# A change to a kernel

A Trainium2 kernel in raw Bass. Each change is traced through the code before it is run; then its result is given, and at the end why.

## The inputs

From the reference program:

~~~python
kernel_name = 'mk_adj_resnorm_d4_adj_r2_5aa681'
~~~

The reference program's inputs, by name, type and shape:

~~~text
x: float32 [16, 512, 128]
adj: float32 [16, 512, 512]
L0_gnn_weight: float32 [128, 128]
L0_gnn_bias: float32 [128]
L1_gnn_W1: float32 [5, 128, 256]
L1_gnn_b1: float32 [5, 256]
L1_gnn_W2: float32 [5, 256, 128]
L1_gnn_b2: float32 [5, 128]
L1_gnn_fusion_w: float32 [5]
L2_gnn_W_w: float32 [128, 128]
L2_gnn_W_b: float32 [128]
L2_gnn_a_w: float32 [256]
L2_gnn_a_b: float32 [1]
L3_gnn_w_se: float32 [3, 128]
L3_gnn_b_se: float32 [3]
L3_gnn_conv1_w: float32 [128, 128, 1]
L3_gnn_bn1_g: float32 [128]
L3_gnn_bn1_b: float32 [128]
L3_gnn_bn1_m: float32 [128]
L3_gnn_bn1_v: float32 [128]
L3_gnn_conv2_w: float32 [128, 128, 17]
L3_gnn_bn2_g: float32 [128]
L3_gnn_bn2_b: float32 [128]
L3_gnn_bn2_m: float32 [128]
L3_gnn_bn2_v: float32 [128]
L3_gnn_w_msg: float32 [128, 128]
L3_gnn_b_msg: float32 [128]
L3_gnn_w_ih: float32 [384, 256]
L3_gnn_b_ih: float32 [384]
L3_gnn_w_hh: float32 [384, 128]
L3_gnn_b_hh: float32 [384]
~~~

## The kernel

This version passes the check below. Parts that the changes do not touch are left out, as marked.

~~~python
import concourse.bass as bass
from concourse import mybir
from contextlib import ExitStack
B, N, D = 16, 512, 128
NC = N // 128
HID = 256
GROUPS = [[(0, 25)], [(0, 9)], [(0, 1), (9, 15)], [(6, 9), (12, 15)], [(3, 6), (9, 12)]]
NG = len(GROUPS)
NODES = 25
PT, PJ = 3, 5
NT = PT + 1
R = PJ * NODES
SUB = 15
NU = R + (NG - 1) * PJ * SUB
SPAN = [(g[0][0], g[-1][1]) for g in GROUPS]
TAPS = 17
PAD = TAPS // 2
EVEN, ODD = TAPS // 2 + 1, TAPS // 2
HALF = N // 2
# ... lines 20 to 25 left out
A1, A2, WB, G1, BB1, M1, V1, G2, BB2, M2, V2, BIH, BHH, HB = 0, 1, 2, 3, 4, 5, 6, 7, 8, 9, 10, 11, 14, 17
NROWS = HB + NG * HID // 128
# ... lines 28 to 31 left out
def network_kernel(nc, a, out):
# ... lines 33 to 36 left out
    X = mybir.AxisListType.X
    ctx = ExitStack()
    with ctx:
# ... lines 40 to 45 left out
        def f(ap):
            return ap.bitcast(f32)
# ... lines 48 to 50 left out
        bank = low + [pair[:, 0, :], pair[:, 1, :], ctx.enter_context(nc.psum_tensor("bank7", [128, 512], f32))]
# ... lines 52 to 55 left out
        AG_BANK = bank[5]
# ... lines 57 to 59 left out
        ident = sb("ident", [128, 128])
        ones = sb("ones", [128, 128])
# ... lines 62 to 71 left out
        msg_bias = sb("msg_bias", [64, NC, D], f32r)
        ones_r = sb("ones_r", [64, 128], f32r)
        cols = sb("cols", [128, NROWS])
        bn_scale = sb("bn_scale", [128, 2])
# ... lines 76 to 79 left out
        adj_nat = [sb(f"adj_nat{i}", [128, NC, N]) for i in range(2)]
        x_nat = [sb(f"x_nat{i}", [128, NC, D]) for i in range(2)]
# ... lines 82 to 86 left out
        x_hi = sb("x_hi", [128, NC, D], f32r)
        x_lo = sb("x_lo", [128, NC, D], f32r)
        x1 = sb("x1", [128, NC, D])
        x2 = sb("x2", [128, NC, D])
        y3 = sb("y3", [128, NC, D])
        agg_sb = sb("agg_sb", [128, N])
# ... lines 93 to 96 left out
        x3 = sb("x3", [128, NC, D])
        st = [sb(f"st{i}", [128, NC, 6]) for i in range(4)]
        mv = [sb(f"mv{i}", [128, NC, 2]) for i in range(4)]
        ve = [sb(f"ve{i}", [128, NC]) for i in range(4)]
        rs = [sb(f"rs{i}", [128, NC]) for i in range(4)]
        aT = [sb(f"aT{i}", [128, NC, N]) for i in range(2)]
        first = ExitStack()
# ... lines 104 to 112 stand in the diff
        nat_c2 = xt[0][:, :, :, :].rearrange("p j c d -> p (j c d)")[:, 0:D * TAPS].rearrange("p (i k) -> p i k", k=TAPS)
        nat_sum = xt[1][:, :, :, :].rearrange("p j c d -> p (j c d)")[:, 0:D * ODD].rearrange("p (i k) -> p i k", k=ODD)
        aPT = [early(f"aPT{i}", [128, NC, R]) for i in range(2)]
        TTs = early("TTs", [128, PT, R])
        xP = early("xP", [128, PT, D])
        x1P = early("x1P", [128, PT, D])
        A5 = early("A5", [128, NT, NG, R])
        U = A5[:, 0:PT].rearrange("p t g n -> p t (g n)")[:, :, 0:NU]
        nadjT = early("nadjT", [128, NT, NG, R])
        U0 = early("U0", [128, NG, NODES])
        hT0 = early("hT0", [128, 2 * NG, NODES])
        red0 = early("red0", [128, D])
        hw1 = early("hw1", [128, NG, HID])
        hw2 = early("hw2", [128, NG, 2, D])
# ... lines 127 to 132 left out
        nat_ww = early("nat_ww", [128, 2, 128])
        nat_w1 = early("nat_w1", [128, 128])
        nat_se = early("nat_se", [128, 128])
        nat_c1 = early("nat_c1", [128, 128])
        abc = early("abc", [128, 2, 128])
        msg_bias_f = early("msg_bias_f", [64, NC, D])
        vrows = early("vrows", [32, 128])
        fw = early("fw", [128, 4, NG])
# ... lines 141 to 143 left out
        deg = early("deg", [128, 4, NT * NG])
# ... lines 145 to 147 left out
        mvP = early("mvP", [128, PT, 2])
        veP = early("veP", [128, PT])
        rsP = early("rsP", [128, PT])
# ... lines 151 to 172 left out
        base = sb("base", [128, 2, HALF])
# ... lines 174 to 182 left out
        def hold(eng, s, count):
            if not (isinstance(count, int) and count <= 0):
                eng.wait_ge(s, count)
                eng.nop(nofuse=True)
# ... lines 187 to 206 left out
        def ch(c):
            return slice(c * 128, (c + 1) * 128)
        def bc(ap, n):
            return ap.unsqueeze(1).to_broadcast([ap.shape[0], n, ap.shape[-1]])
        def spread(ap, n):
            return ap.unsqueeze(2).to_broadcast([ap.shape[0], ap.shape[-1], n])
# ... lines 213 to 216 left out
        x_in, adj_in, f_in = sems("x_in", 2), sems("adj_in", 2), sems("f_in", 2)
        fused_out = sem("fused_out")
        pe_aT, ac_aT, dv_aTlo = sems("pe_aT", NC), sems("ac_aT", NC), sems("dv_aTlo", NC)
        ac_xhi, dv_xlo, po_xb = sem("ac_xhi"), sem("dv_xlo"), sem("po_xb")
        pe_agg1, ac_agg1, pe_out0, dv_y1 = sem("pe_agg1"), sem("ac_agg1"), sem("pe_out0"), sem("dv_y1")
        dv_st, dv_mv, dv_ve, po_rs = sems("dv_st", 4), sems("dv_mv", 4), sems("dv_ve", 4), sems("po_rs", 4)
# ... lines 223 to 227 left out
        pe_out2, dv_q0, dv_q1, dv_dq, dv_y3, dv_x3 = [sem(n) for n in (
            "pe_out2", "dv_q0", "dv_q1", "dv_dq", "dv_y3", "dv_x3")]
        before = []
        def ready(names):
# ... lines 232 to 239 stand in the diff
        q_wps, q_whi, q_wlo = ready("q_wps q_whi q_wlo")
        q_fuse, q_fe, q_own, q_x1c, q_nP, q_aThi = ready("q_fuse q_fe q_own q_x1c q_nP q_aThi")
        q_aP, q_aPT, q_TT, q_TTs, q_o = ready("q_aP q_aPT q_TT q_TTs q_o")
        q_xPb, q_rsP = ready("q_xPb q_rsP")
        q_A1, q_A5, q_dg1, q_dg2, q_dgz, q_dgp, q_dgi, q_B, q_BT, q_nT = ready("q_A1 q_A5 q_dg1 q_dg2 q_dgz q_dgp q_dgi q_B q_BT q_nT")
        q_U0, q_U0s, q_hid0, q_S0, q_S0s, q_o0 = ready("q_U0 q_U0s q_hid0 q_S0 q_S0s q_o0")
        q_U, q_Us, q_hid, q_hT, q_S2, q_S2s, q_o2, q_ob, q_fu = ready("q_U q_Us q_hid q_hT q_S2 q_S2s q_o2 q_ob q_fu")
        blocks = ([nat_w1[:, :], nat_ww[:, 1, :], nat_se[:, :]], [nat_se[:, :], nat_c1[:, :]]
                  + [nat_ih[:, g, h, :] for g in range(3) for h in range(2)] + [nat_hh[:, g, :] for g in range(3)]
# ... lines 249 to 255 stand in the diff
            if i < TAPS:
                return TAP + 2 * (i - EVEN) + 1
            return TAP + TAPS - 1 if i == TAPS + EVEN - 1 else SUMTAP + i - TAPS
        with nc.Block() as block:
            @block.sync
# ... lines 261 to 272 stand in the diff
                    sp.dma_start(xt[t][:, :, :, :].rearrange("p j c d -> p j (c d)"),
# ... lines 274 to 285 stand in the diff
                x_tile(1)
                x_tile(2)
                for j in range(PJ):
                    sp.dma_start(xP[NODES * j:NODES * (j + 1), :, :],
                                 a["x"][1:B].rearrange(five, j=PJ)[j, 0:NODES]).then_inc(q_xP, 16)
# ... lines 291 to 299 left out
                for row in (0, 32):
                    for c in range(NC):
                        sp.dma_start(msg_bias_f[row:row + 1, c, :], a["L3_gnn_b_msg"].unsqueeze(0)).then_inc(q_mbf, 16)
            @block.gpsimd
# ... lines 304 to 314 stand in the diff
                g.memset(msg_bias_f[:, :, :], 0.0).then_inc(q_zero, 1)
                pool.wait_ge(q_ident, 1)
                pool.wait_ge(q_zero, 2)
                g.tensor_copy(plainT[:, 0, D:D + 1], ident[:, 0:1]).then_inc(q_unit, 1)
# ... lines 319 to 340 left out
            def _(act):
# ... lines 342 to 351 left out
                def copy_rows(t):
                    act.wait_ge(q_aP, t + 1)
                    if t > 1:
                        act.wait_ge(q_TT, t - 1)
                    s.activation(aPT[t % 2][:, :, :], bank[4 if t == 0 else 7][:, 0:NC * R].rearrange(
# ... lines 357 to 363 stand in the diff
                def relu_hidden(gi):
                    for h in range(2):
# ... lines 366 to 368 left out
                        lo, hi = SPAN[gi]
# ... lines 370 to 378 left out
                def round_weights(k):
                    act.wait_ge(q_wps, k + 2)
                    w_bank = W_BANK[k + 1]
                    if k < 0:
                        s.activation(wseT[:, :], w_bank[:, 256:259], ACT.Identity)
                        s.activation(plainT[:, :, 0:D], w_bank[:, 0:256].rearrange("p (a b) -> p a b", a=2),
                                     ACT.Identity).then_inc(q_whi, 1)
                    else:
                        s.activation(w_hi[:, 4 * k:4 * k + 4, :], w_bank[:, :].rearrange("p (a b) -> p a b", a=4),
                                     ACT.Identity).then_inc(q_whi, 1)
                act.wait_ge(x_in[0], 16)
                s.activation(x_hi[:, :, :], x_nat[0][:, :, :], ACT.Identity).then_inc(ac_xhi, 1)
# ... lines 391 to 452 stand in the diff
            def _(dve):
                v = nc.vector
# ... lines 455 to 457 left out
                def degrees(rows_, lo, hi, k):
                    d = deg[0:rows_, :, lo:hi]
                    dve.wait_ge(q_A5, k)
                    v.tensor_scalar(d[:, 1], d[:, 3], 0.0, None, ALU.is_equal).then_inc(q_dg1, 1)
                    dve.wait_ge(q_dg1, k)
                    v.tensor_tensor(d[:, 0], d[:, 3], d[:, 1], ALU.add).then_inc(q_dg2, 1)
                    v.tensor_scalar(d[:, 1], d[:, 1], -1.0, 1.0, ALU.mult, ALU.add).then_inc(q_dgz, 1)
                def inverse_degrees(rows_, lo, hi, k):
                    dve.wait_ge(q_dgz, k)
                    dve.wait_ge(q_dgp, k)
# ... lines 468 to 473 stand in the diff
                                    spread(deg[0:R, 3, NG * t:NG * t + 4], R), ALU.mult).then_inc(q_nT, 1)
                def rest_of_weights(k):
                    if k >= 0:
                        dve.wait_ge(q_whi, k + 2)
                        v.tensor_tensor(w_lo[:, 4 * k:4 * k + 4, :], W_BANK[k + 1][:, :].rearrange("p (a b) -> p a b", a=4),
                                        f(w_hi[:, 4 * k:4 * k + 4, :]), ALU.subtract).then_inc(q_wlo, 1)
# ... lines 480 to 503 left out
                def dot(j, c):
                    return v.tensor_tensor_reduce(prod[:, j, c, :], x2[:, c, :], v12[:, j, :], 1.0, 0.0,
                                                  ALU.mult, ALU.add, ef[:, j, c:c + 1])
                v.memset(CM, 0.0).then_inc(q_mask, 1)
                dve.wait_ge(q_mask, 1)
                for gi, spans in enumerate(GROUPS):
# ... lines 510 to 546 stand in the diff
                                ALU.add).then_inc(dv_y1, 1)
                hold(dve, dv_y1, 1)
                first_statistics(0, lambda c: x1[:, c, :])
# ... lines 550 to 560 stand in the diff
                for c in range(1, NC):
# ... lines 562 to 571 stand in the diff
                v.tensor_scalar(fw[:, 1, :], fw[:, 0, :], fmx[:, 0:1], None, ALU.subtract).then_inc(q_fuse, 1)
                dve.wait_ge(q_hid0, 1)
                v.tensor_tensor(hT0[:, :, :], bank[4][:, 0:2 * NG * NODES].rearrange("p (g n) -> p g n", n=NODES),
                                spread(cols[:, HB:HB + 2 * NG], NODES), ALU.add).then_inc(q_own, 1)
                dve.wait_ge(q_own, 1)
                v.tensor_scalar(hT0[:, :, :], hT0[:, :, :], 0.0, None, ALU.max).then_inc(q_own, 2)
                dve.wait_ge(q_fe, 1)
                v.reduce_sum(fmx[:, 1:2], fw[:, 2, :], X).then_inc(q_fuse, 1)
                dve.wait_ge(q_fuse, 3)
                v.reciprocal(fmx[:, 2:3], fmx[:, 1:2]).then_inc(q_fuse, 1)
# ... lines 582 to 584 left out
                v.scalar_tensor_tensor(hb2[0:R, :, :], hb2[0:R, :, :], -1.0, spread(wm[0:R, :], D), ALU.mult,
                                       ALU.mult).then_inc(q_fuse, 1)
                dve.wait_ge(q_fuse, 6)
                v.reduce_sum(hsum[0:R, :], hb2[0:R, :, :].rearrange("p g d -> p d g"), X).then_inc(q_fuse, 1)
# ... lines 589 to 594 stand in the diff
                v.tensor_tensor(c12[:, 0:1], c12[:, 0:1], ab_col[:, :], ALU.add)
                hold(dve, dv_x1r, 1)
# ... lines 597 to 609 stand in the diff
                for gi in range(NG):
                    o = bank[4][0:NODES, ch(gi)] if gi < 4 else bank[6][0:NODES, 0:D]
# ... lines 612 to 619 left out
                v.tensor_tensor(x1[0:NODES, 0, :], red0[0:NODES, :], fused_in[0][:, :], ALU.add).then_inc(dv_fused, 1)
                hold(dve, dv_fused, 1)
                v.bn_stats(st[1][:, 0, :], x1[:, 0, :]).then_inc(dv_st[1], 1)
                hold(dve, dv_st[1], 1)
# ... lines 624 to 631 stand in the diff
                hold(dve, dv_x2, 1)
                dot(1, 0).then_inc(dv_f, 1)
                hold(dve, ac_pf, 1)
                v.tensor_copy(x_hi[:, :, 0], pef[:, 1, :]).then_inc(dv_pfh, 1)
                dve.wait_ge(dv_pfh, 1)
                v.tensor_tensor(x_lo[:, :, 0], pef[:, 1, :], f(x_hi[:, :, 0]), ALU.subtract).then_inc(dv_pf, 1)
                for c in range(NC):
# ... lines 639 to 647 stand in the diff
                v.tensor_tensor(bn_bias[:, :], cols[:, M1:M2 + 1:M2 - M1], bn_scale[:, :], ALU.mult).then_inc(q_bns, 1)
                dve.wait_ge(q_bns, 2)
                v.tensor_tensor(bn_bias[:, :], cols[:, BB1:BB2 + 1:BB2 - BB1], bn_bias[:, :], ALU.subtract)
                v.tensor_tensor(gate_bias[:, 0:2], cols[:, BIH:BIH + 2], cols[:, BHH:BHH + 2], ALU.add).then_inc(q_gb, 1)
                dve.wait_ge(q_gb, 1)
                v.tensor_scalar(gate_bias[:, 0:2], gate_bias[:, 0:2], 0.5, None, ALU.mult)
                v.tensor_scalar(gate_bias[:, 2:3], cols[:, BHH + 2:BHH + 3], 0.5, None, ALU.mult).then_inc(q_gb, 1)
# ... lines 655 to 667 stand in the diff
                                ALU.add).then_inc(q_nP, 1)
                hold(dve, q_nP, 1)
                for t in range(PT):
                    last = v.bn_stats(stP[0:R, t, :], x1P[0:R, t, :])
                last.then_inc(q_nP, 1)
                hold(dve, q_nP, 2)
                for t in range(PT):
                    last = v.bn_aggr(mvP[0:R, t, :], stP[0:R, t, :])
# ... lines 676 to 681 stand in the diff
                                pef[:, 0, :].rearrange("p (b c) -> p b c", b=2), ALU.mult).then_inc(dv_q0, 1)
# ... lines 683 to 687 left out
                for c in range(NC):
# ... lines 689 to 725 stand in the diff
            @block.tensor
            def _(pe):
# ... lines 728 to 734 stand in the diff
                    last.then_inc(q_aP, 1)
                def block_rows(t):
                    pe.wait_ge(q_B, t + 1)
                    if t == 0:
                        for gi in range(NG):
                            last = t_.transpose(bank[6][0:NODES, NODES * gi:NODES * (gi + 1)],
                                                A5[0:NODES, 0, gi, 0:NODES], ident[0:NODES, 0:NODES])
                    else:
                        for mc in (t - 1, 3):
                            pe.wait_ge(ac_aT[mc], 1)
                        for gi in range(NG):
                            o = bank[t - 1][0:R, R * gi:R * (gi + 1)] if gi < 4 else bank[3][0:R, R * (t - 1):R * t]
                            last = t_.transpose(o, A5[0:R, t, gi, :], ident[0:R, 0:R])
                    last.then_inc(q_BT, 1)
                def own_sums(t, graphs):
                    pe.wait_ge(q_aPT, t + 1)
# ... lines 751 to 758 stand in the diff
                    pe.wait_ge(q_TTs, t + 1)
                    return t_.matmul(bank[7][0:R, ch(t)], TTs[:, t, :], w0[:, :], start=True, stop=True)
                def hidden(gi):
                    pe.wait_ge(q_Us, PT)
                    lo, hi = SPAN[gi]
# ... lines 764 to 789 left out
                def transpose_weights(k):
                    for i, w in enumerate(blocks[0] if k < 0 else blocks[1][4 * k:4 * k + 4]):
                        last = t_.transpose(W_BANK[k + 1][:, ch(i)], w, ident[:, :])
                    last.then_inc(q_wps, 1)
                def transpose_second(mc):
                    if mc > 1:
                        pe.wait_ge(dv_aTlo[mc - 2], 2)
                    for c in range(NC):
                        last = t_.transpose(AT_BANK[mc % 2][:, ch(c)], adj_nat[1][:, c, ch(mc)], ident[:, :])
                    last.then_inc(pe_aT[mc], 1)
# ... lines 800 to 803 left out
                last.then_inc(q_mt, 1)
                pe.wait_ge(adj_in[0], 16)
                for mc in range(NC):
# ... lines 807 to 826 stand in the diff
                    last = t_.matmul(AG_BANK[:, ch(c)], agg_sb[:, ch(c)], w0[:, :], start=True, stop=True)
# ... lines 828 to 839 stand in the diff
                for j in range(2):
# ... lines 841 to 855 stand in the diff
                    o = bank[5][0:NODES, ch(gi)] if gi < 4 else bank[6][0:NODES, 0:D]
# ... lines 857 to 875 stand in the diff
                    pe.wait_ge(dv_xs[mc], 1)
# ... lines 877 to 907 stand in the diff
                for t in range(PT):
                    t_.matmul(bank[2 + t][:, 0:R], x1P[0:R, t, :], nadjT[0:R, t + 1, 0, :], start=True, stop=True)
# ... lines 910 to 926 stand in the diff
                pe.wait_ge(q_mb, 3)
                pe.wait_ge(q_wlo, NW // 4)
# ... lines 929 to 1468 left out
~~~

## The check

Each version is built for the chip and then run in the instruction-level simulator with its race detector on. The run must end, and the outputs must be finite and agree with the reference within bounds. A version can fail by a data race, a semaphore race, a deadlock, NaN or inf, wrong values, a read of memory that it has not written, or a refusal by the build. The simulator fills memory that was never written with NaN and refuses most reads of bytes that still belong to an earlier tile.

## Change 1, to the kernel above

~~~diff
--- before.py
+++ after.py
@@ -104,9 +104,11 @@
         def early(name, shape, dt=f32):
             return first.enter_context(nc.sbuf_tensor(name, shape, dt))
         flat1 = adj_nat[1][:, :, :].rearrange("p c m -> p (c m)")
-        A0 = flat1[:, 0:NT * R].rearrange("p (t n) -> p t n", t=NT)
-        CM = flat1[:, 512:512 + NG * R].rearrange("p (g n) -> p g n", g=NG)
-        GM = flat1[:, 1152:1152 + NG * R].rearrange("p (g n) -> p g n", g=NG)
+        CM = flat1[:, 0:NG * R].rearrange("p (g n) -> p g n", g=NG)
+        GM = flat1[:, 640:640 + NG * R].rearrange("p (g n) -> p g n", g=NG)
+        BD = flat1[:, 1280:1280 + R]
+        EY = flat1[:, 1408:1408 + NODES]
+        AB = flat1[:, 1440:1440 + NT * NODES].rearrange("p (t n) -> p t n", t=NT)
         adjP = aT[1][:, 0:PT, :]
         S0, tmp0 = prod[:, 0], prod[:, 1]
         xt = [early(f"xt{i}", [128, PJ, NC, D]) for i in range(PT)]
@@ -232,8 +234,8 @@
             made = [nc.alloc_semaphore(name=name) for name in names.split()]
             before.extend(made)
             return made
-        q_zero, q_ident, q_mask, q_mt, q_gm, q_unit = ready("q_zero q_ident q_mask q_mt q_gm q_unit")
-        q_cst, q_cst2, q_row, q_blk, q_adjP, q_xP, q_h, q_ww, q_wt, q_wc2, q_mbf = ready("q_cst q_cst2 q_row q_blk q_adjP q_xP q_h q_ww q_wt q_wc2 q_mbf")
+        q_zero, q_ident, q_bd, q_mask, q_mt, q_gm, q_unit = ready("q_zero q_ident q_bd q_mask q_mt q_gm q_unit")
+        q_cst, q_cst2, q_row, q_adjP, q_xP, q_h, q_ww, q_wt, q_wc2, q_mbf = ready("q_cst q_cst2 q_row q_adjP q_xP q_h q_ww q_wt q_wc2 q_mbf")
         q_xr = ready("q_xr0 q_xr1 q_xr2")
         q_cols, q_colsb, q_bnv, q_bnr, q_bns, q_sc1, q_sc2, q_sum = ready("q_cols q_colsb q_bnv q_bnr q_bns q_sc1 q_sc2 q_sum")
         q_abc, q_v, q_vsb, q_c12, q_gb, q_mb = ready("q_abc q_v q_vsb q_c12 q_gb q_mb")
@@ -249,7 +251,8 @@
                   + [nat_c2[:, :, k] for k in range(TAPS)] + [nat_sum[:, :, k] for k in range(ODD)])
         W_BANK = [bank[i] for i in (4, 1, 4, 6, 5, 0, 1, 6, 5, 0)]
         TT_BANK = [bank[4], bank[7], bank[0]]
-        LATE = [[4], [5], [6, 7], [8], []]
+        LATE = [[2], [3], [4, 5], [6, 7], [8]]
+        LATE_AT = [[2], [3], [], [], []]
         def tapblk(i):
             if i < EVEN:
                 return TAP + 2 * i
@@ -261,12 +264,7 @@
             def _(sp):
                 sp.dma_start(x_nat[0][:, :, :], x_v[0]).then_inc(x_in[0], 16)
                 sp.dma_start(adj_nat[0][:, :, :], adj_v[0]).then_inc(adj_in[0], 16)
-                sp.wait_ge(q_zero, 1)
                 rows = a["adj"][1:B].rearrange("(t j) n m -> j n t m", j=PJ)
-                sp.dma_start(A0[0:NODES, 0, 0:NODES], a["adj"][0, 0:NODES, 0:NODES]).then_inc(q_blk, 16)
-                for j in range(PJ):
-                    sp.dma_start(A0[NODES * j:NODES * (j + 1), 1:NT, NODES * j:NODES * (j + 1)],
-                                 rows[j, 0:NODES, :, 0:NODES]).then_inc(q_blk, 16)
                 for j in range(PJ):
                     sp.dma_start(adjP[NODES * j:NODES * (j + 1), :, :], rows[j, 0:NODES]).then_inc(q_adjP, 16)
                 def x_tile(t):
@@ -274,12 +272,13 @@
                                  a["x"][1 + PJ * t:1 + PJ * (t + 1)].rearrange("j (p c) d -> p j (c d)", p=128)).then_inc(q_xr[t], 16)
                 x_tile(0)
                 sp.dma_start(hw1[:, :, :], a["L1_gnn_W1"].rearrange("g i h -> i g h")).then_inc(q_h, 16)
-                sp.dma_start(hw2[:, :, :, :], a["L1_gnn_W2"].rearrange("g (h p) o -> p g h o", h=2)).then_inc(q_h, 16)
                 for dst, src in ((fw[:, 0, :], a["L1_gnn_fusion_w"].partition_broadcast(128)),
                                  (hb2[:, :, :], a["L1_gnn_b2"].partition_broadcast(128)),
                                  (ab_col[:, :], a["L2_gnn_a_b"].partition_broadcast(128)),
                                  (se_bias[:, :], a["L3_gnn_b_se"].partition_broadcast(128))):
                     sp.dma_start(dst, src).then_inc(q_cst2, 16)
+                sp.dma_start(hw2[:, :, :, :], a["L1_gnn_W2"].rearrange("g (h p) o -> p g h o", h=2)).then_inc(q_h, 16)
+                sp.wait_ge(q_zero, 1)
                 sp.dma_start(nat_ww[:, 0, :], a["L2_gnn_W_w"]).then_inc(q_ww, 16)
                 sp.dma_start(nat_ww[:, 1, :], a["L3_gnn_w_msg"]).then_inc(q_ww, 16)
                 sp.dma_start(nat_se[0:3, :], a["L3_gnn_w_se"]).then_inc(q_ww, 16)
@@ -304,11 +303,17 @@
             def _(pool):
                 g = nc.gpsimd
                 g.memset(ident[:, :], 0.0)
-                g.memset(nat_se[:, :], 0.0)
-                g.memset(A0, 0.0).then_inc(q_zero, 1)
+                g.memset(BD, 1.0)
+                g.memset(nat_se[:, :], 0.0).then_inc(q_zero, 1)
                 pool.wait_ge(q_zero, 1)
                 g.affine_select(out=ident[:, :], in_=ident[:, :], compare_op=ALU.not_equal, fill=1.0, base=0,
                                 pattern=[[-1, 128]], channel_multiplier=1).then_inc(q_ident, 1)
+                BD3 = BD[0:R].rearrange("p (j n) -> p j n", j=PJ)
+                g.affine_select(out=BD3, in_=BD3, compare_op=ALU.is_ge, fill=0.0, base=0,
+                                pattern=[[-NODES, PJ], [0, NODES]], channel_multiplier=1).then_inc(q_bd, 1)
+                pool.wait_ge(q_bd, 1)
+                g.affine_select(out=BD3, in_=BD3, compare_op=ALU.is_ge, fill=0.0, base=NODES - 1,
+                                pattern=[[NODES, PJ], [0, NODES]], channel_multiplier=-1).then_inc(q_bd, 1)
                 for tile_, value in ((neg_half[:, :], -0.5), (ones[:, :], 1.0), (f(ones_r[:, :]), 1.0), (c1[:, :, :], 0.0),
                                      (plainT[:, 0, D:DX], 0.0), (f(G[:, :, :, :]), 0.0)):
                     g.memset(tile_, value)
@@ -357,7 +362,10 @@
                         "p (c r) -> p c r", c=NC), ACT.Identity).then_inc(q_aPT, 1)
                 def copy_sums(t):
                     act.wait_ge(q_TT, t + 1)
-                    s.activation(TTs[:, t, :], TT_BANK[t][:, 0:R], ACT.Identity).then_inc(q_TTs, 1)
+                    s.activation(TTs[:, t, 0:R - NODES].rearrange("p (j n) -> p j n", n=NODES),
+                                 TT_BANK[t][:, 0:(PJ - 1) * R].rearrange("p (j n) -> p j n", n=R)[:, :, 0:NODES], ACT.Identity)
+                    s.activation(TTs[:, t, R - NODES:R], TT_BANK[t][:, (PJ - 1) * R - NODES:(PJ - 1) * R], ACT.Identity
+                                 ).then_inc(q_TTs, 1)
                 def copy_u(t):
                     act.wait_ge(q_U, t + 1)
                     s.activation(U[:, t, :], bank[2 + t][:, 0:NU], ACT.Identity).then_inc(q_Us, 1)
@@ -391,62 +399,60 @@
                 for mc in range(NC):
                     act.wait_ge(pe_aT[mc], 1)
                     s.activation(aT_hi[:, mc, :], bank[mc][:, :], ACT.Identity).then_inc(q_aThi, 1)
+                act.wait_ge(q_cols, 1)
+                s.activation(cols[:, :], bank[7][:, 0:NROWS], ACT.Identity).then_inc(q_colsb, 1)
+                act.wait_ge(pe_agg1, 1)
+                s.activation(agg_sb[:, :], AG_BANK[:, :], ACT.Identity).then_inc(ac_agg1, 1)
                 copy_rows(0)
                 copy_rows(1)
-                act.wait_ge(pe_agg1, 1)
-                s.activation(agg_sb[:, :], AG_BANK[:, :], ACT.Identity).then_inc(ac_agg1, 1)
-                act.wait_ge(q_cols, 1)
-                s.activation(cols[:, :], bank[7][:, 0:NROWS], ACT.Identity).then_inc(q_colsb, 1)
-                for mc in range(NC):
+                for mc in (2, 0, 1, 3):
                     act.wait_ge(dv_aTlo[mc], 1)
                     s.activation(aT[0][:, mc, :], bank[mc][:, :], ACT.Identity).then_inc(ac_aT[mc], 1)
-                copy_rows(2)
                 act.wait_ge(q_U0, 1)
                 s.activation(U0[:, :, :], bank[6][:, 0:R].rearrange("p (g n) -> p g n", g=NG), ACT.Identity).then_inc(q_U0s, 1)
                 copy_sums(0)
+                copy_rows(2)
+                act.wait_ge(q_fuse, 2)
+                s.activation(fw[:, 2, :], fw[:, 1, :], ACT.Exp).then_inc(q_fe, 1)
                 act.wait_ge(q_v, 1)
                 s.activation(v12[:, :, :], bank[7][:, 128:384].rearrange("p (a b) -> p a b", a=2),
                              ACT.Identity).then_inc(q_vsb, 1)
-                act.wait_ge(q_fuse, 2)
-                s.activation(fw[:, 2, :], fw[:, 1, :], ACT.Exp).then_inc(q_fe, 1)
                 act.wait_ge(q_S0, 1)
                 s.activation(S0[0:NODES, 0:4, :], bank[5][0:NODES, :].rearrange("p (g d) -> p g d", g=4), ACT.Identity)
                 s.activation(S0[0:NODES, 4, :], bank[6][0:NODES, 0:D], ACT.Identity).then_inc(q_S0s, 1)
+                copy_sums(1)
+                round_weights(-1)
                 act.wait_ge(dv_f, 1)
                 s.activation(pef[:, 1, :], ef[:, 1, :], ACT.Exp, bias=c12[:, 1:2]).then_inc(ac_pf, 1)
                 hold(act, ac_pf, 1)
                 for c in range(NC):
                     s.activation(x_hi[:, c, 1:D], x2[:, c, 1:D], ACT.Identity, scale=pef[:, 1, c:c + 1]).then_inc(ac_xs[c], 1)
-                copy_sums(1)
-                round_weights(-1)
+                copy_sums(2)
                 act.wait_ge(dv_e, 1)
                 s.activation(pef[:, 0, :], ef[:, 0, :], ACT.Exp, bias=c12[:, 0:1]).then_inc(ac_pe, 1)
                 act.wait_ge(pe_agg2, 1)
                 s.activation(agg_sb[:, :], AG_BANK[:, :], ACT.Identity).then_inc(ac_agg2, 1)
+                round_weights(0)
                 act.wait_ge(x_in[1], 16)
                 s.activation(x_hi[:, :, :], x_nat[1][:, :, :], ACT.Identity).then_inc(ac_xhi, 1)
-                copy_sums(2)
-                round_weights(0)
                 round_weights(1)
-                act.wait_ge(q_mbf, 16 * 2 * NC)
-                s.activation(msg_bias[:, :, :], msg_bias_f[:, :, :], ACT.Identity).then_inc(q_mb, 1)
                 def split_second(mc):
                     act.wait_ge(pe_aT[mc], 2)
                     s.activation(aT_hi[:, mc, :], AT_BANK[mc % 2][:, :], ACT.Identity)
                     s.activation(aT[1][:, mc, :], AT_BANK[mc % 2][:, :], ACT.Identity).then_inc(ac_aT[mc], 1)
                 split_second(0)
-                round_weights(2)
-                round_weights(3)
-                split_second(1)
                 for t in range(PT):
                     copy_u(t)
                 relu_hidden(0)
-                split_second(2)
-                split_second(3)
+                split_second(1)
+                act.wait_ge(q_mbf, 16 * 2 * NC)
+                s.activation(msg_bias[:, :, :], msg_bias_f[:, :, :], ACT.Identity).then_inc(q_mb, 1)
                 for gi in range(NG):
                     copy_s2(gi)
                     if gi + 1 < NG:
                         relu_hidden(gi + 1)
+                    for mc in LATE_AT[gi]:
+                        split_second(mc)
                     for k in LATE[gi]:
                         round_weights(k)
             @block.vector
@@ -468,6 +474,13 @@
                     v.tensor_tensor(deg[0:rows_, 3, lo:hi], deg[0:rows_, 2, lo:hi], deg[0:rows_, 1, lo:hi],
                                     ALU.mult).then_inc(q_dgi, 1)
                     dve.wait_ge(q_dgi, k)
+                def mask_blocks(t):
+                    for gi in range(NG):
+                        last = v.tensor_tensor_reduce(A5[0:R, t, gi, :].rearrange("p (j n) -> p j n", j=PJ),
+                                                      bc(AB[0:R, t, :], PJ),
+                                                      GM[0:R, gi, :].rearrange("p (j n) -> p j n", j=PJ), 1.0, 0.0,
+                                                      ALU.mult, ALU.add, deg[0:R, 3, NG * t + gi:NG * t + gi + 1])
+                    return last
                 def scale_columns(t):
                     dve.wait_ge(q_BT, t + 1)
                     v.tensor_tensor(nadjT[0:R, t, 0:4, :], bank[t - 1][0:R, 0:4 * R].rearrange("p (a b) -> p a b", a=4),
@@ -510,37 +523,40 @@
                     for lo, hi in spans:
                         last = v.memset(CM[:, gi, :].rearrange("p (j n) -> p j n", n=NODES)[:, :, lo:hi], 1.0)
                 last.then_inc(q_mask, 1)
+                dve.wait_ge(q_ident, 1)
+                v.reduce_sum(EY[0:R], ident[0:R, 0:R].rearrange("p (j n) -> p n j", n=NODES), X).then_inc(q_A1, 1)
                 dve.wait_ge(q_zero, 2)
                 v.memset(f(G[:, :, 0, 11:13]), 1.0)
                 v.memset(f(G[:, :, 1, 9:11]), 1.0)
                 dve.wait_ge(q_mt, 1)
                 v.tensor_tensor(GM[0:R, 0:4, :], bank[5][0:R, 0:4 * R].rearrange("p (a b) -> p a b", a=4), CM[0:R, 0:4, :], ALU.mult)
-                v.tensor_tensor(GM[0:R, 4, :], bank[6][0:R, 0:R], CM[0:R, 4, :], ALU.mult)
+                v.tensor_tensor(GM[0:R, 4, :], bank[6][0:R, 0:R], CM[0:R, 4, :], ALU.mult).then_inc(q_gm, 1)
                 v.tensor_copy(rm[0:R, 0:4], bank[5][0:R, 0:3 * R + 1:R])
                 v.tensor_copy(rm[0:R, 4:5], bank[6][0:R, 0:1]).then_inc(q_gm, 1)
+                dve.wait_ge(q_bd, 2)
+                dve.wait_ge(q_gm, 1)
+                v.tensor_tensor(GM[0:R, :, :], GM[0:R, :, :], bc(BD[0:R], NG), ALU.mult).then_inc(q_gm, 1)
                 dve.wait_ge(ac_xhi, 1)
                 v.tensor_tensor(x_lo[:, :, :], x_nat[0][:, :, :], f(x_hi[:, :, :]), ALU.subtract).then_inc(dv_xlo, 1)
                 for mc in range(NC):
                     rest_of_adjacency(mc)
-                dve.wait_ge(q_blk, 16 * (PJ + 1))
-                dve.wait_ge(q_gm, 1)
-                dve.wait_ge(q_ident, 1)
-                v.tensor_tensor(A0[0:R], A0[0:R], bc(ident[0:R, 0:R], NT), ALU.add).then_inc(q_A1, 1)
-                hold(dve, q_A1, 1)
+                dve.wait_ge(adj_in[0], 16)
+                dve.wait_ge(q_gm, 3)
+                v.tensor_tensor(AB[0:NODES, 0, :], adj_nat[0][0:NODES, 0, 0:NODES], ident[0:NODES, 0:NODES], ALU.add
+                                ).then_inc(q_A1, 1)
+                hold(dve, q_A1, 2)
                 for gi in range(NG):
-                    last = v.tensor_tensor_reduce(A5[0:NODES, 0, gi, 0:NODES], A0[0:NODES, 0, 0:NODES], GM[0:NODES, gi, 0:NODES],
+                    last = v.tensor_tensor_reduce(A5[0:NODES, 0, gi, 0:NODES], AB[0:NODES, 0, :], GM[0:NODES, gi, 0:NODES],
                                                   1.0, 0.0, ALU.mult, ALU.add, deg[0:NODES, 3, gi:gi + 1])
                 last.then_inc(q_A5, 1)
                 degrees(NODES, 0, NG, 1)
-                for t in range(1, NT):
-                    for gi in range(NG):
-                        last = v.tensor_tensor_reduce(A5[0:R, t, gi, :], A0[0:R, t, :], GM[0:R, gi, :], 1.0, 0.0,
-                                                      ALU.mult, ALU.add, deg[0:R, 3, NG * t + gi:NG * t + gi + 1])
-                last.then_inc(q_A5, 1)
+                dve.wait_ge(q_adjP, 16 * PJ)
+                v.tensor_tensor(AB[0:R, 1:NT, :], adjP[0:R, :, 0:NODES], bc(EY[0:R], PT), ALU.add).then_inc(q_A1, 1)
+                hold(dve, q_A1, 3)
+                mask_blocks(1)
                 inverse_degrees(NODES, 0, NG, 1)
                 v.tensor_tensor(A5[0:NODES, 0, :, 0:NODES], A5[0:NODES, 0, :, 0:NODES],
                                 spread(deg[0:NODES, 3, 0:NG], NODES), ALU.mult).then_inc(q_B, 1)
-                degrees(R, NG, NT * NG, 2)
                 dve.wait_ge(pe_out0, 1)
                 dve.wait_ge(po_xb, 1)
                 v.tensor_tensor(x1[:, :, :], AG_BANK[:, :].rearrange("p (c d) -> p c d", c=NC), x1[:, :, :],
@@ -550,11 +566,7 @@
                 dve.wait_ge(q_BT, 1)
                 v.tensor_tensor(nadjT[0:NODES, 0, :, 0:NODES], bank[6][0:NODES, 0:R].rearrange("p (g n) -> p g n", g=NG),
                                 spread(deg[0:NODES, 3, 0:NG], NODES), ALU.mult).then_inc(q_nT, 1)
-                dve.wait_ge(q_colsb, 1)
-                dve.nop(nofuse=True)
-                for j in range(2):
-                    last = v.tensor_scalar(abc[:, j, :], ones[:, :], cols[:, A1 + j:A1 + j + 1], None, ALU.mult)
-                last.then_inc(q_abc, 1)
+                mask_blocks(2)
                 hold(dve, po_rs[0], 1)
                 v.tensor_scalar(x1[:, 0, :], x1[:, 0, :], mv[0][:, 0, 0:1], rs[0][:, 0:1], ALU.subtract,
                                 ALU.mult).then_inc(dv_x1, 1)
@@ -562,10 +574,14 @@
                     last = v.tensor_scalar(x2[:, c, :], x1[:, c, :], mv[0][:, c, 0:1], rs[0][:, c:c + 1],
                                            ALU.subtract, ALU.mult)
                 last.then_inc(dv_x1r, 1)
+                mask_blocks(3).then_inc(q_A5, 1)
+                degrees(R, NG, NT * NG, 2)
+                dve.wait_ge(q_colsb, 1)
+                dve.nop(nofuse=True)
                 v.tensor_scalar(bn_bias[:, :], cols[:, V1:V2 + 1:V2 - V1], EPS, None, ALU.add).then_inc(q_bnv, 1)
-                inverse_degrees(R, NG, NT * NG, 2)
-                for t in range(1, NT):
-                    v.tensor_tensor(A5[0:R, t], A5[0:R, t], spread(deg[0:R, 3, NG * t:NG * (t + 1)], R), ALU.mult).then_inc(q_B, 1)
+                for j in range(2):
+                    last = v.tensor_scalar(abc[:, j, :], ones[:, :], cols[:, A1 + j:A1 + j + 1], None, ALU.mult)
+                last.then_inc(q_abc, 1)
                 dve.wait_ge(q_cst2, 16 * 4)
                 v.reduce_max(fmx[:, 0:1], fw[:, 0, :], X).then_inc(q_fuse, 1)
                 dve.wait_ge(q_fuse, 1)
@@ -589,6 +605,9 @@
                 dve.wait_ge(q_fuse, 7)
                 dve.wait_ge(dv_x1, 1)
                 v.tensor_tensor(fused_in[0][:, :], x1[0:NODES, 0, :], hsum[0:NODES, :], ALU.subtract).then_inc(q_x1c, 1)
+                inverse_degrees(R, NG, NT * NG, 2)
+                for t in range(1, NT):
+                    v.tensor_tensor(A5[0:R, t], A5[0:R, t], spread(deg[0:R, 3, NG * t:NG * (t + 1)], R), ALU.mult).then_inc(q_B, 1)
                 dve.wait_ge(q_vsb, 1)
                 v.tensor_copy(c12[:, :], bank[7][:, 384:386]).then_inc(q_c12, 1)
                 dve.wait_ge(q_c12, 1)
@@ -597,13 +616,6 @@
                 for c in range(1, NC):
                     last = dot(1, c)
                 last.then_inc(q_own, 1)
-                dve.wait_ge(q_ww, 16 * 3)
-                dve.nop(nofuse=True)
-                v.tensor_scalar(nat_w1[:, 1:D], nat_ww[:, 0, 1:D], nat_ww[:, 0, 0:1], None, ALU.subtract)
-                v.tensor_copy(nat_w1[:, 0:1], cols[:, WB:WB + 1]).then_inc(q_sc1, 1)
-                scale_columns(1)
-                scale_columns(2)
-                scale_columns(3)
                 dve.wait_ge(q_own, 4)
                 dve.wait_ge(q_o0, 1)
                 dve.nop(nofuse=True)
@@ -624,8 +636,7 @@
                 v.bn_aggr(mv[1][:, 0, :], st[1][:, 0, :]).then_inc(dv_mv[1], 1)
                 hold(dve, dv_mv[1], 1)
                 v.tensor_scalar(ve[1][:, 0:1], mv[1][:, 0, 1:2], EPS, None, ALU.add).then_inc(dv_ve[1], 1)
-                v.tensor_tensor(nadjT[0:R, 1:NT, 4, :], bank[3][0:R, 0:PT * R].rearrange("p (a b) -> p a b", a=PT),
-                                spread(deg[0:R, 3, NG + 4:NT * NG:NG], R), ALU.mult).then_inc(q_nT, 1)
+                scale_columns(1)
                 hold(dve, po_rs[1], 1)
                 v.tensor_scalar(x2[:, 0, :], x1[:, 0, :], mv[1][:, 0, 0:1], rs[1][:, 0:1], ALU.subtract,
                                 ALU.mult).then_inc(dv_x2, 1)
@@ -639,9 +650,17 @@
                     hold(dve, ac_xs[c], 1)
                     v.scalar_tensor_tensor(x_lo[:, c, 1:D], x2[:, c, 1:D], pef[:, 1, c:c + 1], f(x_hi[:, c, 1:D]),
                                            ALU.mult, ALU.subtract).then_inc(dv_xs[c], 1)
+                dve.wait_ge(q_ww, 16 * 3)
+                dve.nop(nofuse=True)
+                v.tensor_scalar(nat_w1[:, 1:D], nat_ww[:, 0, 1:D], nat_ww[:, 0, 0:1], None, ALU.subtract)
+                v.tensor_copy(nat_w1[:, 0:1], cols[:, WB:WB + 1]).then_inc(q_sc1, 1)
                 for c in range(NC):
                     last = dot(0, c)
                 last.then_inc(dv_e, 1)
+                scale_columns(2)
+                scale_columns(3)
+                v.tensor_tensor(nadjT[0:R, 1:NT, 4, :], bank[3][0:R, 0:PT * R].rearrange("p (a b) -> p a b", a=PT),
+                                spread(deg[0:R, 3, NG + 4:NT * NG:NG], R), ALU.mult).then_inc(q_nT, 1)
                 dve.wait_ge(q_bnr, 1)
                 v.tensor_tensor(bn_scale[:, :], bn_scale[:, :], cols[:, G1:G2 + 1:G2 - G1], ALU.mult).then_inc(q_bns, 1)
                 dve.wait_ge(q_bns, 1)
@@ -655,13 +674,6 @@
                 dve.wait_ge(q_wt, 16 * 3)
                 dve.nop(nofuse=True)
                 v.tensor_scalar(nat_c1[:, :], nat_c1[:, :], bn_scale[:, 0:1], None, ALU.mult).then_inc(q_sc1, 1)
-                dve.wait_ge(q_bns, 2)
-                dve.wait_ge(q_wc2, 16)
-                dve.nop(nofuse=True)
-                v.tensor_scalar(nat_c2, nat_c2, bn_scale[:, 1:2], None, ALU.mult).then_inc(q_sc2, 1)
-                dve.wait_ge(q_sc2, 1)
-                dve.wait_ge(q_TT, 2)
-                v.tensor_tensor(nat_sum, nat_c2[:, :, 0:TAPS - 1:2], nat_c2[:, :, 1:TAPS:2], ALU.add).then_inc(q_sum, 1)
                 dve.wait_ge(q_o, 1)
                 dve.wait_ge(q_xPb, 1)
                 v.tensor_tensor(x1P[0:R, :, :], bank[7][0:R, 0:PT * D].rearrange("p (t d) -> p t d", t=PT), xP[0:R, :, :],
@@ -676,6 +688,13 @@
                 last.then_inc(q_nP, 1)
                 hold(dve, q_nP, 3)
                 v.tensor_scalar(veP[0:R, :], mvP[0:R, :, 1], EPS, None, ALU.add).then_inc(q_nP, 1)
+                rest_of_weights(0)
+                rest_of_weights(1)
+                hold(dve, q_rsP, 1)
+                for t in range(PT):
+                    last = v.tensor_scalar(x1P[0:R, t, :], x1P[0:R, t, :], mvP[0:R, t, 0:1], rsP[0:R, t:t + 1], ALU.subtract,
+                                           ALU.mult)
+                last.then_inc(q_nP, 1)
                 hold(dve, pe_out2, 1)
                 hold(dve, ac_pe, 1)
                 v.tensor_tensor(dq[:, 0, :].rearrange("p (b c) -> p b c", b=2), OUT2[:, :, :, D],
@@ -689,37 +708,35 @@
                     last = v.scalar_tensor_tensor(y3[:, c, :], OUT2[:, c // 2, c % 2, 0:D], dq[:, 2, c:c + 1],
                                                   x2[:, c, :], ALU.mult, ALU.add)
                 last.then_inc(dv_y3, 1)
+                dve.wait_ge(q_bns, 2)
+                dve.wait_ge(q_wc2, 16)
+                dve.nop(nofuse=True)
+                v.tensor_scalar(nat_c2, nat_c2, bn_scale[:, 1:2], None, ALU.mult).then_inc(q_sc2, 1)
+                dve.wait_ge(q_sc2, 1)
+                dve.wait_ge(q_TT, 2)
+                v.tensor_tensor(nat_sum, nat_c2[:, :, 0:TAPS - 1:2], nat_c2[:, :, 1:TAPS:2], ALU.add).then_inc(q_sum, 1)
                 hold(dve, dv_y3, 1)
                 first_statistics(2, lambda c: y3[:, c, :])
-                rest_of_weights(0)
-                rest_of_weights(1)
-                hold(dve, q_rsP, 1)
-                for t in range(PT):
-                    last = v.tensor_scalar(x1P[0:R, t, :], x1P[0:R, t, :], mvP[0:R, t, 0:1], rsP[0:R, t:t + 1], ALU.subtract,
-                                           ALU.mult)
-                last.then_inc(q_nP, 1)
-                hold(dve, po_rs[2], 1)
-                for c in range(NC):
-                    last = v.tensor_scalar(x3[:, c, :], y3[:, c, :], mv[2][:, c, 0:1], rs[2][:, c:c + 1], ALU.subtract, ALU.mult)
-                last.then_inc(dv_x3, 1)
-                rest_of_weights(2)
-                rest_of_weights(3)
-                dve.wait_ge(ac_xhi, 2)
-                v.tensor_tensor(x_lo[:, :, :], x_nat[1][:, :, :], f(x_hi[:, :, :]), ALU.subtract).then_inc(dv_xlo, 1)
                 def rest_of_second(mc):
                     dve.wait_ge(ac_aT[mc], 2)
                     v.tensor_tensor(aT_lo[:, mc, :], AT_BANK[mc % 2][:, :], f(aT_hi[:, mc, :]), ALU.subtract
                                     ).then_inc(dv_aTlo[mc], 1)
                 rest_of_second(0)
                 rest_of_second(1)
-                rest_of_second(2)
-                rest_of_second(3)
+                hold(dve, po_rs[2], 1)
+                for c in range(NC):
+                    last = v.tensor_scalar(x3[:, c, :], y3[:, c, :], mv[2][:, c, 0:1], rs[2][:, c:c + 1], ALU.subtract, ALU.mult)
+                last.then_inc(dv_x3, 1)
+                dve.wait_ge(ac_xhi, 2)
+                v.tensor_tensor(x_lo[:, :, :], x_nat[1][:, :, :], f(x_hi[:, :, :]), ALU.subtract).then_inc(dv_xlo, 1)
                 dve.wait_ge(q_mb, 1)
                 v.tensor_tensor(msg_bias_f[32:64, :, :], msg_bias_f[32:64, :, :], f(msg_bias[32:64, :, :]), ALU.subtract
                                 ).then_inc(q_mb, 1)
                 dve.wait_ge(q_mb, 2)
                 v.tensor_copy(msg_bias[32:64, :, :], msg_bias_f[32:64, :, :]).then_inc(q_mb, 1)
                 for gi in range(NG):
+                    for mc in LATE_AT[gi]:
+                        rest_of_second(mc)
                     for k in LATE[gi]:
                         rest_of_weights(k)
                     add_group(gi)
@@ -728,7 +745,7 @@
                 t_ = nc.tensor
                 def transpose_rows(t):
                     if t > 1:
-                        pe.wait_ge(q_colsb, 1)
+                        pe.wait_ge(q_aPT, t)
                     o = bank[4 if t == 0 else 7]
                     for mc in range(NC):
                         last = t_.transpose(o[:, R * mc:R * (mc + 1)], adjP[0:R, t, mc:N:NC], ident[0:R, 0:R])
@@ -751,8 +768,9 @@
                     pe.wait_ge(q_xr[t], 16)
                     for j in graphs:
                         for mc in range(NC):
-                            last = t_.matmul(TT_BANK[t][:, NODES * j:NODES * (j + 1)], xt[t][:, j, mc, :],
-                                             aPT[t % 2][:, mc, NODES * j:NODES * (j + 1)], start=(mc == 0), stop=(mc == NC - 1))
+                            lo = 0 if j < PJ - 1 else NODES
+                            last = t_.matmul(TT_BANK[t][:, 100 * j:100 * (j + 1)], xt[t][:, j, mc, :],
+                                             aPT[t % 2][:, mc, lo:lo + 100], start=(mc == 0), stop=(mc == NC - 1))
                     if PJ - 1 in graphs:
                         last.then_inc(q_TT, 1)
                 def own_outputs(t):
@@ -807,20 +825,20 @@
                     for c in range(NC):
                         last = t_.transpose(bank[mc][:, ch(c)], adj_nat[0][:, c, ch(mc)], ident[:, :])
                     last.then_inc(pe_aT[mc], 1)
-                pe.wait_ge(q_adjP, 16 * PJ)
-                transpose_rows(0)
-                transpose_rows(1)
+                pe.wait_ge(q_row, 16 * 13)
+                pe.wait_ge(q_gm, 2)
+                t_.transpose(bank[7][:, 0:NROWS], vrows[0:NROWS, :], ident[0:NROWS, 0:NROWS]).then_inc(q_cols, 1)
                 pe.wait_ge(ac_xhi, 1)
                 pe.wait_ge(dv_xlo, 1)
-                pe.wait_ge(q_gm, 1)
                 for mc in range(NC):
                     pe.wait_ge(dv_aTlo[mc], 1)
                     last = three(pe, AG_BANK[:, :], x_hi[:, mc, :], x_lo[:, mc, :], aT_hi[:, mc, :], aT_lo[:, mc, :],
                                  mc == 0, mc == NC - 1)
                 last.then_inc(pe_agg1, 1)
-                pe.wait_ge(q_row, 16 * 13)
-                pe.wait_ge(q_aPT, 2)
-                t_.transpose(bank[7][:, 0:NROWS], vrows[0:NROWS, :], ident[0:NROWS, 0:NROWS]).then_inc(q_cols, 1)
+                pe.wait_ge(q_adjP, 16 * PJ)
+                pe.wait_ge(q_colsb, 1)
+                transpose_rows(0)
+                transpose_rows(1)
                 pe.wait_ge(ac_agg1, 1)
                 pe.wait_ge(q_cst, 16 * 2)
                 for c in range(NC):
@@ -828,12 +846,19 @@
                 last.then_inc(pe_out0, 1)
                 block_rows(0)
                 transpose_rows(2)
-                own_sums(0, (0, 1, 2))
+                own_sums(0, (0, 1, 2, 3))
                 pe.wait_ge(dv_x1, 1)
                 pe.wait_ge(q_nT, 1)
                 t_.matmul(bank[6][:, 0:R].rearrange("p (g n) -> p g n", g=NG), x1[0:NODES, 0, :], nadjT[0:NODES, 0, :, 0:NODES],
                           start=True, stop=True).then_inc(q_U0, 1)
-                own_sums(0, (3, 4))
+                own_sums(0, (4,))
+                pe.wait_ge(q_U0s, 1)
+                pe.wait_ge(q_h, 16 * 2)
+                pe.wait_ge(ac_aT[2], 1)
+                for i in range(2 * NG):
+                    last = t_.matmul(bank[2][:, NODES * i:NODES * (i + 1)], hw1[:, i // 2, ch(i % 2)], U0[:, i // 2, :],
+                                     start=True, stop=True)
+                last.then_inc(q_hid0, 1)
                 pe.wait_ge(q_abc, 1)
                 pe.wait_ge(q_aPT, 3)
                 pe.wait_ge(q_ww, 16 * 3)
@@ -841,15 +866,6 @@
                     t_.matmul(bank[7][:, ch(1 + j)], abc[:, j, :], nat_ww[:, 0, :], start=True, stop=True)
                     last = t_.matmul(bank[7][:, 384 + j:385 + j], abc[:, j, :], cols[:, WB:WB + 1], start=True, stop=True)
                 last.then_inc(q_v, 1)
-                pe.wait_ge(q_U0s, 1)
-                pe.wait_ge(q_h, 16 * 2)
-                pe.wait_ge(q_TTs, 1)
-                for i in range(2 * NG):
-                    last = t_.matmul(bank[4][:, NODES * i:NODES * (i + 1)], hw1[:, i // 2, ch(i % 2)], U0[:, i // 2, :],
-                                     start=True, stop=True)
-                last.then_inc(q_hid0, 1)
-                block_rows(1)
-                block_rows(2)
                 pe.wait_ge(q_own, 3)
                 pe.wait_ge(dv_y1, 1)
                 for gi in range(NG):
@@ -857,19 +873,25 @@
                     for h in range(2):
                         last = t_.matmul(o, hT0[:, 2 * gi + h, :], hw2[:, gi, h, :], start=(h == 0), stop=(h == 1))
                 last.then_inc(q_S0, 1)
-                block_rows(3)
+                block_rows(1)
                 pe.wait_ge(q_S0s, 1)
+                pe.wait_ge(q_TTs, 1)
                 for gi in range(NG):
                     o = bank[4][0:NODES, ch(gi)] if gi < 4 else bank[6][0:NODES, 0:D]
                     last = t_.matmul(o, nadjT[0:NODES, 0, gi, 0:NODES], S0[0:NODES, gi, :], start=True, stop=True)
                 last.then_inc(q_o0, 1)
+                block_rows(2)
+                block_rows(3)
                 pe.wait_ge(q_c12, 1)
                 own_sums(1, range(PJ))
+                pe.wait_ge(q_nT, 2)
+                own_sums(2, range(PJ))
                 pe.wait_ge(q_own, 5)
                 pe.wait_ge(q_sc1, 1)
                 transpose_weights(-1)
-                pe.wait_ge(q_nT, 2)
-                own_sums(2, (0, 1, 2))
+                for t in range(PT):
+                    last = own_outputs(t)
+                last.then_inc(q_o, 1)
                 pe.wait_ge(dv_pf, 1)
                 for mc in range(NC):
                     pe.wait_ge(ac_xs[mc], 1)
@@ -877,31 +899,20 @@
                     last = three(pe, AG_BANK[:, :], x_hi[:, mc, :], x_lo[:, mc, :], aT_hi[:, mc, :], aT_lo[:, mc, :],
                                  mc == 0, mc == NC - 1)
                 last.then_inc(pe_agg2, 1)
-                own_sums(2, (3,))
+                pe.wait_ge(q_wt, 16 * 3)
+                pe.wait_ge(q_sc1, 2)
+                pe.wait_ge(q_nT, 3)
+                transpose_weights(0)
                 pe.wait_ge(ac_agg2, 1)
                 pe.wait_ge(q_whi, 1)
                 pe.wait_ge(q_unit, 1)
                 for c in range(NC):
                     last = t_.matmul(OUT2[:, c // 2, c % 2, :], agg_sb[:, ch(c)], wwT, start=True, stop=True)
                 last.then_inc(pe_out2, 1)
-                own_sums(2, (4,))
-                for t in range(PT):
-                    last = own_outputs(t)
-                last.then_inc(q_o, 1)
-                pe.wait_ge(q_wt, 16 * 3)
-                pe.wait_ge(q_sc1, 2)
-                pe.wait_ge(q_nT, 3)
-                transpose_weights(0)
                 transpose_weights(1)
                 pe.wait_ge(adj_in[1], 16)
                 pe.wait_ge(q_TTs, PT)
                 transpose_second(0)
-                pe.wait_ge(q_sum, 1)
-                pe.wait_ge(dv_y3, 1)
-                transpose_weights(2)
-                transpose_weights(3)
-                pe.wait_ge(q_wlo, 1)
-                transpose_second(1)
                 pe.wait_ge(q_wlo, 2)
                 pe.wait_ge(q_nP, 5)
                 pe.wait_ge(q_nT, NT + 1)
@@ -910,17 +921,20 @@
                     t_.matmul(bank[2 + t][:, R:NU].rearrange("p (g j n) -> p g j n", g=NG - 1, j=PJ), x1P[0:R, t, :],
                               nadjT[0:R, t + 1, 1:NG, :].rearrange("p g (j n) -> p g j n", j=PJ)[:, :, :, 0:SUB],
                               start=True, stop=True).then_inc(q_U, 1)
-                transpose_second(2)
-                transpose_second(3)
                 hidden(0)
+                transpose_second(1)
+                pe.wait_ge(q_sum, 1)
+                pe.wait_ge(dv_y3, 1)
                 for gi in range(NG):
                     second_layer(gi)
                     if gi + 1 < NG:
                         hidden(gi + 1)
+                    for mc in LATE_AT[gi]:
+                        transpose_second(mc)
                     for k in LATE[gi]:
                         if k in (4, 5):
                             pe.wait_ge(dv_aTlo[k - 2], 2)
-                        else:
+                        elif k > 5:
                             pe.wait_ge(q_wlo, {6: 3, 7: 4, 8: 5}[k])
                         transpose_weights(k)
                     mix_nodes(gi)
~~~

### Trace

1. The diff, hunk by hunk.
- Masks: A0 goes. CM, GM, BD, EY and AB are laid out in flat1 (adj_nat[1]).
- Semaphores: q_bd is added, q_blk removed. LATE is changed and LATE_AT added.
- sync: block DMAs and their q_zero wait go; hw2 moves after the constants; q_zero wait before nat_ww.
- gpsimd: BD gets a memset and two affine_selects.
- scalar: copy_sums reads 100-column products; cols, agg, copy_rows, copy_sums, round_weights, split_second are reordered.
- vector: mask_blocks is added; EY, AB, degrees, abc, inverse_degrees, nat_w1 (q_sc1), scale_columns, nat_c2, rest_of_weights and rest_of_second move.
- tensor: own_sums is 100 columns wide; hid0 moves from bank 4 to bank 2; block_rows, own_sums, own_outputs, transpose_weights and transpose_second are reordered.

2. Mask layout. CM covers 0:625, GM 640:1265, BD 1280:1405, EY 1408:1433, AB 1440:1540, out of 2048 columns. Nothing overlaps. BD is set to 1.0 before q_zero. The first affine_select waits q_zero and the second waits q_bd 1. DVE waits q_bd 2 and q_gm 1 before the GM product, and the first readers of GM wait q_gm 3 (increments on GM[4], on rm and on the product). Each has a named writer ahead of it. The DMA that later refills adj_nat[1] is in lines left out, so its wait cannot be seen.

3. AB and EY. EY sums ident over j after q_ident 1, and q_A1 becomes 1. AB[:,0] adds the corner of adj_nat[0] after adj_in[0] 16 (q_A1 2). AB[:,1:NT] reads adjP after q_adjP 80 (q_A1 3). The holds ask for 2 and 3, which match. mask_blocks(3) raises q_A5 to 2, as degrees(..., 2) expects.

4. own_sums width. For j=0 the product fills 0:100 and graph 0 sits at 0:25. For j=2 it fills 200:300, with graph 2 at 200+50=250, which is 2R. For j=4, lo=25, so graph 4's rows 100:125 sit at 400+75=475. copy_sums takes 25 columns from each R-wide group for j=0..3, then 475:500. The indices agree, and 500 fits a 512-column bank.

5. Bank 7 under the wider sums. q_v results lie in 128:386. ACT copies v12, and DVE copies 384:386 after q_vsb, then raises q_c12; PE waits q_c12 before own_sums(1). That line orders both readers before the overwrite.
Bank 0: own_sums(2) waits q_nT 2, which scale_columns(1) raises after reading bank 0. Closed.

6. hid0. PE now writes `bank[2][:, NODES * i:NODES * (i + 1)]` and raises q_hid0. The consumer is in the printed kernel and in no hunk: `dve.wait_ge(q_hid0, 1)` followed by `v.tensor_tensor(hT0[:, :, :], bank[4][:, 0:2 * NG * NODES]...`. Does anything put hid0 into bank 4? No. Bank 4 holds own_sums(0) in 0:500 at that point, so hT0 takes graph sums in place of the hidden layer. The values are finite, written, and ordered by PE's program order before q_hid0, so this is a wrong-value fault. ACT's copy_sums(0) also reads bank 4, and PE's removed `pe.wait_ge(q_TTs, 1)` no longer orders it before DVE's read. The Trainium skill's PSUM page says two engines reading one bank and quadrant at once collide; here that is possible, not certain.

7. The moved round_weights(-1). New ACT order after S0s:
- `copy_sums(1)`
- `round_weights(-1)`
- `act.wait_ge(dv_f, 1)`, then pef with `.then_inc(ac_pf, 1)`, then the four x_hi with ac_xs[c].

round_weights(-1) opens with `act.wait_ge(q_wps, k + 2)`, that is q_wps >= 1. Which instruction raises q_wps? Only transpose_weights, on PE, and the first call in PE order is transpose_weights(-1).

8. What PE needs for that call. The lines are `pe.wait_ge(q_own, 5)`, `pe.wait_ge(q_sc1, 1)`, `transpose_weights(-1)`. Who raises q_sc1? There are two printed increments: the copy into nat_w1[:, 0:1], and the scaling of nat_c1. PE's later `pe.wait_ge(q_sc1, 2)` before transpose_weights(0) agrees with a count of two. The nat_w1 block was removed from before the scale_columns calls and now stands after the loop over dv_xs.

9. What DVE needs to reach nat_w1. In DVE order:
- `dot(1, 0).then_inc(dv_f, 1)`
- `hold(dve, ac_pf, 1)`
- x_hi and x_lo columns 0
- for c = 0, 1, 2, 3: `hold(dve, ac_xs[c], 1)`
- `dve.wait_ge(q_ww, 16 * 3)`, nat_w1, `q_sc1` becomes 1.

hold is a real wait_ge for a positive count. So q_sc1 = 1 requires ac_pf = 1 and every ac_xs[c] = 1.

10. Close the loop with values. ACT stands at q_wps >= 1 with q_wps = 0, so ac_pf = 0. DVE, having raised dv_f, stands at ac_pf >= 1. PE stands at q_sc1 >= 1 with q_sc1 = 0, so q_wps stays 0. Could one engine step around its wait? Each wait stands in its engine's own instruction stream ahead of the instruction that would release the next, and the one increment of ac_pf is behind ACT's wait. Before the change ACT did ac_pf and ac_xs ahead of round_weights(-1), and DVE raised q_sc1 ahead of ac_pf; both escapes were removed together. The cycle ACT → PE → DVE → ACT is closed on every schedule.

11. Do the engines get that far? copy_sums(1) needs q_TT 2, which own_sums(1) raises after q_c12; c12 needs q_vsb, from ACT after q_v. q_v needs q_abc, set on DVE before the q_hid0 wait. block_rows(1) needs q_B 2, raised on DVE after q_x1c and before q_vsb. scale_columns(1) needs q_BT 2, from block_rows(1). own_sums(2) needs q_nT 2, from scale_columns(1). No earlier cycle shows in the printed lines.

12. Later moves. own_outputs(0) overwrites bank 7 after q_TTs 1 while copy_sums(1) reads that bank, but transpose_weights(-1)'s q_sc1 wait stands between them, and q_sc1 lies behind ac_pf, which ACT raises after copy_sums(1). The LATE, LATE_AT and split_second moves lie behind the stopped point and are never reached.

13. Weighing. The bank 4 read in step 6 would spoil hT0, yet it shows only when outputs are compared, and the run should not end. Its read-against-read overlap with ACT depends on timing: PE still has ten hid0 matmuls to do after q_TT, so ACT's short copies likely finish first. The three-engine wait cycle is certain. The forecast is a hang, with ACT at q_wps, PE at q_sc1 and DVE at ac_pf.

Verdict before the run: it deadlocks (chance of passing: 2 in 100).

### Result

The version failed with a data race.

~~~text
PsumBankConflict: PSUM bank conflict (core 0): DVE READ(bank4) and the earlier Activation READ(bank4) both use PSUM bank 4, partitions 0-31, and nothing orders them: the earlier instruction is Activation instruction #31 and engine DVE is only synchronized with Activation instructions through #29.
Prior Instruction I-182 : ACT Activation out=[dt.float32@TTs_set+100:[[375, 128], [1, 25]]] in=[dt.float32@bank4_set+475:[[512, 128], [1, 25]], 0, 1, 0] func=ActivationFunctionType.Identity  update:S[q_TTs]++1
Current Instruction I-412 : DVE TensorTensor wait:S[q_hid0]>=1 out=[dt.float32@hT0_set:[[250, 128], [1, 250]]] in=[dt.float32@bank4_set:[[512, 128], [1, 250]], dt.float32@cols_set+17:[[27, 128], [1, 10], [0, 25]]] op=AluOpType.add  update:S[q_own]++1
~~~

## Trying a fix

Step 6 found this: I-412 is the hT0 read of bank 4 after q_hid0, I-182 the second read of copy_sums(0); hid0 stands in bank 2. The read must follow it. Step 10's cycle also needs round_weights(-1) behind ACT's ac_xs increments.

~~~diff
--- before.py
+++ after.py
@@ -422,5 +422,4 @@
                 s.activation(S0[0:NODES, 4, :], bank[6][0:NODES, 0:D], ACT.Identity).then_inc(q_S0s, 1)
                 copy_sums(1)
-                round_weights(-1)
                 act.wait_ge(dv_f, 1)
                 s.activation(pef[:, 1, :], ef[:, 1, :], ACT.Exp, bias=c12[:, 1:2]).then_inc(ac_pf, 1)
@@ -428,4 +427,5 @@
                 for c in range(NC):
                     s.activation(x_hi[:, c, 1:D], x2[:, c, 1:D], ACT.Identity, scale=pef[:, 1, c:c + 1]).then_inc(ac_xs[c], 1)
+                round_weights(-1)
                 copy_sums(2)
                 act.wait_ge(dv_e, 1)
@@ -588,5 +588,5 @@
                 v.tensor_scalar(fw[:, 1, :], fw[:, 0, :], fmx[:, 0:1], None, ALU.subtract).then_inc(q_fuse, 1)
                 dve.wait_ge(q_hid0, 1)
-                v.tensor_tensor(hT0[:, :, :], bank[4][:, 0:2 * NG * NODES].rearrange("p (g n) -> p g n", n=NODES),
+                v.tensor_tensor(hT0[:, :, :], bank[2][:, 0:2 * NG * NODES].rearrange("p (g n) -> p g n", n=NODES),
                                 spread(cols[:, HB:HB + 2 * NG], NODES), ALU.add).then_inc(q_own, 1)
                 dve.wait_ge(q_own, 1)
~~~

PE waits ac_aT[2] before writing bank 2 and q_own 3 before block_rows(3) reuses it, so the new read is ordered on both sides. ACT now raises ac_pf and ac_xs before it waits q_wps, so DVE reaches q_sc1 and PE its transposes. copy_sums(1) stays ahead of ac_pf, which still guards bank 7. The totals of all semaphores stay. The late reordering and the left-out refill of adj_nat[1] remain the risk. Chance of passing: 82 in 100.

The patched version passed the check.

The run confirms the two changes together; neither was run alone, the predicted hang never showed, and the patched version was not run on a chip. The patch cures the race and the wrong values. It gives up the early place of `round_weights(-1)`; copy_sums(1) keeps its own. So "also needs" in the cause is too strong: the nat_w1 block could instead go back ahead of `dot(1, 0).then_inc(dv_f, 1)` on DVE.

## Why change 1 failed

The rule is on the Trainium skill's PSUM page and in the message: two engines on one bank and quadrant at once collide, reads included, even at disjoint columns. Before the change `pe.wait_ge(q_TTs, 1)` stood ahead of the hid0 matmuls, so q_hid0 followed the copy of copy_sums(0), and bank 4 was the right address.

A chip would be harmed: even if the reads miss each other, hT0 takes graph sums for the hidden layer.

The second fault, a wait cycle, was traced but never reached by a run. Its rule: an engine must not wait for a count whose increment lies behind that engine's own later increments.

The trace in hindsight. Step 6 quoted the stale `bank[4]` read and the lost wait, and its "possible, not certain" holds for a collision on a chip, but it judged the read only "a wrong-value fault". Step 13 then leaned on "ACT's short copies likely finish first" and said that the read "shows only when outputs are compared". That is a timing argument, while the race detector asks for an ordering edge, so the verdict named the wrong failure. U0s precedes copy_sums(0) in ACT order, and nothing printed between U0s and q_hid0 waits on q_TTs, so the missing edge could be read from the code. The hT0 add also stands on DVE before the ac_pf wait, so it is met before the hang.

Steps 7 to 10 trace a real cycle in the printed waits; the patched version breaks it, but no run showed the hang itself.

The order that step 12 found for bank 7 survives the patch. copy_sums(1) still precedes ac_pf on ACT, nat_w1 still follows the ac_pf hold on DVE, and PE still waits q_sc1 before own_outputs(0). Moving nat_w1 ahead of dv_f instead would remove that path, so such a repair would also need a wait for q_TTs 2 on PE before own_outputs(0).

To carry over. When a product moves to another PSUM bank, find every reader of the old bank and move those that want the product. For each access to either bank, check that a semaphore path, not likely timing, orders it against the other engines' reads and writes of the same bank and quadrant. Rank such a race by where its instruction stands before any later deadlock.
